# A change to a kernel

A Trainium2 kernel in raw Bass. Each change is traced through the code before it is run; then its result is given, and at the end why.

## The inputs

From the reference program:

~~~python
kernel_name = 'mk_decoder_postln_d2_seqx_r4_39d455'
~~~

The reference program's inputs, by name, type and shape:

~~~text
x: float32 [8, 256, 256]
ctx_768: float32 [8, 77, 192]
L0_attn_W_in: float32 [1024, 256]
L0_attn_conv_w: float32 [512, 4]
L0_attn_conv_b: float32 [512]
L0_attn_W_xproj: float32 [544, 512]
L0_attn_D: float32 [512]
L0_attn_W_out: float32 [256, 512]
L0_xattn_Wq: float32 [256, 1024]
L0_xattn_Wk: float32 [192, 1024]
L0_xattn_Wv: float32 [192, 1024]
L0_xattn_Wo: float32 [1024, 256]
L0_xattn_bo: float32 [256]
L0_ffn_w12: float32 [8, 512, 256]
L0_ffn_w3: float32 [8, 256, 256]
L0_ffn_shared_w1: float32 [1024, 256]
L0_ffn_shared_w2: float32 [1024, 256]
L0_ffn_shared_w3: float32 [256, 1024]
L0_ffn_router_w: float32 [8, 256]
L0_ffn_expert_bias: float32 [8]
L1_attn_w_qkv: float32 [768, 256]
L1_attn_w_out: float32 [256, 256]
L1_attn_b_out: float32 [256]
L1_xattn_Wq: float32 [256, 1024]
L1_xattn_Wk: float32 [192, 1024]
L1_xattn_Wv: float32 [192, 1024]
L1_xattn_Wo: float32 [1024, 256]
L1_xattn_bo: float32 [256]
L1_ffn_g_info: float32 [12, 2, 256]
L1_ffn_W_qkv: float32 [256, 768]
L1_ffn_W_proj: float32 [256, 256]
L1_ffn_b_proj: float32 [256]
~~~

## The kernel

This version passes the check below. Parts that the changes do not touch are left out, as marked.

~~~python
from contextlib import ExitStack
from itertools import chain
import numpy as np
import concourse.bass as bass
from concourse import mybir
F32 = mybir.dt.float32
F32R = mybir.dt.float32r
BF16 = mybir.dt.bfloat16
F16 = mybir.dt.float16
U32 = mybir.dt.uint32
LIFT = float(10 * np.log(2.0))
ALU = mybir.AluOpType
# ... lines 13 to 15 left out
P = 128
B, S, D, CK, CD = 8, 256, 256, 77, 192
# ... lines 18 to 22 left out
A = slice(None)
# ... lines 24 to 31 left out
NS = 4
NU = NE + NS
NT = 23
# ... lines 35 to 38 left out
    at, out = 0, {}
# ... lines 40 to 48 left out
PC, NC_ = places(LAYC)
class Signal:
    def __init__(self, sem, steps):
        self.sem, self.n = sem, 0
        self.value = {s: k + 1 for k, s in enumerate(steps)}
    def at(self, *step):
        return self.sem, self.value[step]
    def up(self, *step):
        self.n += 1
        assert self.value[step] == self.n, (step, self.n)
        return self.sem
# ... lines 60 to 67 left out
def cols(t, *idx):
    return tuple(v[idx] for v in t)
def mm3(pe, o, l, r, start, stop):
    pe.matmul(o, l[0], r[0], start=start, stop=False)
    pe.matmul(o, l[0], r[1], start=False, stop=False)
    return pe.matmul(o, l[1], r[0], start=False, stop=stop)
# ... lines 74 to 94 left out
def together(gens):
    for _ in beside(gens):
        pass
def program(nc, x_in, ctx_in, w0_in, w0f_in, wu_in, wr_in, w1_in, w1f_in, const_in, out, keep, xs, ys):
    es = ExitStack()
    with es:
        def sb(name, n, dt=F32, scope=es):
            return scope.enter_context(nc.sbuf_tensor(name, [P, n], dt))
        def sem(name):
            return es.enter_context(nc.semaphore(name))
        def weights(name, n, scope):
            with ExitStack() as first:
                raw_ = sb(name + "raw", n, F32, first)
            lo = sb(name + "l", n, F32R, scope)
# ... lines 109 to 114 left out
        ident, ones = part(cst, PC, "ident"), part(cst, PC, "ones")
        ropec, ropes = part(cst, PC, "ropec", 2), part(cst, PC, "ropes", 2)
        tri = part(cst, PC, "tri", 8)
        vm, vmi, mhalf, lift = (part(cst, PC, n) for n in ("vm", "vmi", "half", "lift"))
        upper, k256, iota = (part(cst, PC, n) for n in ("upper", "k256", "iota"))
        streams = []
        for i in range(2):
# ... lines 122 to 124 left out
            st.ps = es.enter_context(nc.psum_tensor(f"ps{i}", [P, 2048], F32))
# ... lines 126 to 132 left out
        def bank(st, i, n=512):
            return st.ps[:, 512 * i:512 * i + n]
        def pair(st, i):
            return st.ps[:, 1024 * i:1024 * (i + 1)]
# ... lines 137 to 144 left out
        w1f = sb("w1f", N1F, F32, phw)
        ph2 = ExitStack()
        for st in streams:
            st.m[2] = sb(f"m2{st.i}", 1024, F32, ph2)
            with ExitStack() as after:
                room = sb(f"room{st.i}", 2048, F32, after)
            st.r[2] = sb(f"r2{st.i}", 2048, F32R, ph2)
            st.room = room
        xTall = tuple(sb(f"xTall{i}", 4096, F32R, ph2)[:, :].rearrange("p (k n) -> p k n", k=2) for i in range(2))
        rt = sb("rt", 1024, F32, ph2)
# ... lines 155 to 166 left out
        d_cst, d_ctx, d_w0f, d_kv, d_wr, d_w1f, d_w1, d_wp, d_out = (
            sem(f"d_{n}") for n in ("cst", "ctx", "w0f", "kv", "wr", "w1f", "w1", "wp", "out"))
# ... lines 169 to 175 stand in the diff
        d_kp = [sem(f"d_kp{i}") for i in range(2)]
        LN = ["add", "bs0", "bs1", "ba", "ln"]
# ... lines 178 to 180 left out
        w0_lo_p = Signal(sem("w0_lo_p"), [(n,) for n in W0[2:]])
        ctx_pad = Signal(sem("ctx_pad"), [("pad",)])
# ... lines 183 to 192 stand in the diff
        pick = Signal(sem("choose"), [(k,) for k in range(12)])
        pick_pe = Signal(sem("choose_pe"), [("rows",), ("all",)])
# ... lines 195 to 239 left out
        MOE = [(n, k) for n in range(NS) for k in range(2)]
# ... lines 241 to 248 left out
        def moe_dve(i):
# ... lines 250 to 261 left out
        r_act = Signal(sem("r_act"), [("w", 0), ("xT", 0), ("xT", 1), ("w", 1), ("w", 2), *routed(("silu", 0), ("hi", 0), ("xT", 2), ("w", 3))])
        r_dve = Signal(sem("r_dve"), [("w", 0), ("xT", 0), ("xT", 1), ("w", 1), ("w", 2), *routed(("h", 0), ("lo", 0), ("xT", 2), ("y", -1), ("w", 3)), ("y", NT - 1)])
        r_pool = Signal(sem("r_pool"), [("w", j) for j in TILES])
        for st in streams:
            i, bs = st.i, st.batches
# ... lines 267 to 289 left out
            st.nm_pool = Signal(sem(f"nm_pool{i}"), [("zero",)])
# ... lines 291 to 363 left out
        ext, ext2, den, tmp16, tmpb = (small[:, a:b] for a, b in ((144, 146), (146, 148), (148, 149), (149, 165), (165, 181)))
        gsq = small[:, 192:448]
# ... lines 366 to 374 stand in the diff
        xc = w1f[:, :]
        xsv, ysv = (t.rearrange("(j p k) d -> j p (k d)", p=P, k=2) for t in (xs, ys))
        xtl, xtr = (v.rearrange("p k n -> p (k n)") for v in xTall)
        ruw = [uw[0], (xtl[:, 0:UW], xtl[:, UW:2 * UW]), (xtr[:, 0:UW], xtr[:, UW:2 * UW]), uw[1]]
        ruw = [tuple(w[:, :] for w in u) for u in ruw]
        rraw = [raw[:, 0:UW], raw[:, UW:2 * UW], streams[0].room[:, 0:UW]]
        rx = [rt[:, 0:512], rt[:, 512:1024], streams[0].room[:, UW:2048]]
# ... lines 382 to 389 stand in the diff
            return k2(room[:, 0:12]), k2(room[:, 12:16]), room[:, 16:18]
        def n_room(st):
            return small[:, 448 + 18 * st.i:466 + 18 * st.i]
# ... lines 393 to 399 left out
        def last_moe(eng):
            eng.wait_ge(*r_pe.at("dn", NT - 1))
            for st in streams:
                eng.wait_ge(*st.n_dve.at(st.batches[0], "ln"))
            eng.wait_ge(*w1s["lo"].at("wp"))
# ... lines 405 to 415 left out
        def _(sp):
# ... lines 417 to 430 left out
            load0("wo")
            sp.wait_ge(*zeroed.at("zero"))
            xz = xs.rearrange("(p r) d -> p r d", p=P)
            for a in (0, 23):
                sp.dma_start(xz[:, a:a + 23, :], zero.unsqueeze(1).to_broadcast([P, 23, 256])).then_inc(d_zero, 16)
            last_x0(sp)
            sp.dma_start(wr[:, :], wr_in).then_inc(d_wr, 16)
            def fetch(n):
                i, u = n % 2, NE + n
                if n > 1:
                    sp.wait_ge(*unit["lo"].at(n - 2))
# ... lines 442 to 448 left out
            sp.wait_ge(*gate_dve.at("idx"))
            def fetch_of(j):
                e = sp.value_load(expert[0:1, j:j + 1], min_val=0, max_val=NE - 1)
                if j < 2:
                    sp.wait_ge(*unit["lo"].at(2 + j))
                elif j == 2:
                    sp.wait_ge(*streams[0].moe_pe.at(NS - 1, 1, "dn"))
                else:
                    sp.wait_ge(*r_pool.at("w", j - 3))
                    sp.wait_ge(*r_dve.at("w", j - 3))
                sp.dma_start(rraw[j % 3], wu_in[:, bass.ds(e * UW, UW)]).then_inc(d_u[j % 3], 16)
            def tokens_of(j):
                if j > 2:
                    sp.wait_ge(*r_pe.at("xT", j - 3))
                sp.dma_start(rx[j % 3], xsv[j]).then_inc(d_xs[j % 3], 16)
            def store_of(j):
                sp.wait_ge(*r_dve.at("y", j))
                sp.dma_start(ysv[j], ry[j % 2]).then_inc(d_ys[j % 2], 16)
            fetch_of(0)
            fetch_of(1)
# ... lines 469 to 485 stand in the diff
                for st in streams:
                    b = st.batches[n]
                    sp.wait_ge(*st.q_act.at(b, "c2"))
# ... lines 489 to 508 left out
        def _(pe):
            def tp(o, i, n=128):
                return pe.transpose(o, i, ident[0:n, 0:n])
# ... lines 512 to 676 left out
            def route(st):
                for b in st.batches:
                    if b >= 2:
                        pe.wait_ge(*st.moe_dve.at(b - 2, "xT"))
                    turn_x(st, b, st.moe_pe)
                    yield
            together([route(st) for st in streams])
# ... lines 684 to 706 stand in the diff
                hr = tuple(k2(st.r[2][:, 1024 * i:1024 * (i + 1)]) for i in range(2))
                dn = tuple(k2(w[:, 1024:1536]) for w in uw[n % 2])
                pe.wait_ge(*st.moe_dve.at(n, k, "lo"))
                for t in range(4):
                    for c in range(2):
                        m = mm3(pe, pair(st, pr)[:, 256 * t:256 * (t + 1)], cols(hr, A, c, slice(128 * t, 128 * (t + 1))), cols(dn, A, c), c == 0, c == 1)
                m.then_inc(st.moe_pe.up(n, k, "dn"), 1)
            def moe(st):
# ... lines 715 to 733 stand in the diff
                            m = mm3(pe, bank(st, 2 * pr + c % 2), cols(up, A, q, slice(128 * c, 128 * (c + 1))),
                                    tuple(w[:, q, 512 * half:512 * (half + 1)] for w in xTall), q == 0, q == 1)
                        if c == 1:
# ... lines 737 to 751 stand in the diff
                    for k in range(2):
                        t = tp(bank(st, 0)[:, c * 256 + k * 128:c * 256 + (k + 1) * 128], rx[j % 3][:, 256 * k + 128 * c:256 * k + 128 * (c + 1)])
                t.then_inc(r_pe.up("xT", j), 1)
            def up_of(j):
                st = streams[j % 2]
                up = tuple(k2(w[:, 0:1024]) for w in ruw[j % 4])
                pe.wait_ge(*r_dve.at("xT", j))
                pe.wait_ge(*r_dve.at("w", j))
                pe.wait_ge(*r_pool.at("w", j))
                for i, h in enumerate(("h1", "h2")):
                    if j < 2 and i == 0:
                        pe.wait_ge(*st.moe_act.at(NS - 1, 1, "silu"))
# ... lines 764 to 770 stand in the diff
                    m.then_inc(r_pe.up(h, j), 1)
            def down_of(j):
                st = streams[j % 2]
                dn = tuple(k2(w[:, 1024:1536]) for w in ruw[j % 4])
                hr = tuple(k2(v) for v in rh[j % 2])
                pe.wait_ge(*r_dve.at("lo", j))
                if j > 1:
                    pe.wait_ge(*r_dve.at("y", j - 2))
# ... lines 779 to 785 left out
            for j in TILES:
                up_of(j)
                if j + 2 < NT:
                    turn_tokens(j + 2)
                if j:
# ... lines 791 to 797 stand in the diff
                for j in range(2):
                    for k in range(2):
                        mm3(pe, bank(st, 2 + j), cols(xT, A, k, slice(j * 128, (j + 1) * 128)), cols(w, A, k, slice(0, 512)), k == 0, k == 1)
# ... lines 801 to 858 left out
            def a1(st, b):
                v, sig, act_, dve_ = a_views(st), st.a_pe, st.a_act, st.a_dve
                pe.wait_ge(*st.n_dve.at(b, "ln"))
                turn_x(st, b, sig)
# ... lines 863 to 868 stand in the diff
                pe.wait_ge(*st.a_pool.at(b, "z"))
                pe.wait_ge(*act_.at(b, "va"))
                turn_heads(pair(st, 0), v, 16, G4, [0])
                turn_heads(pair(st, 1), v, 0, [0, 1], [0])
                yield
                pe.wait_ge(*dve_.at(b, "t1"))
                turn_heads(pair(st, 0), v, 16, G4, [1]).then_inc(sig.up(b, "tk"), 1)
                turn_heads(pair(st, 1), v, 0, [0, 1], [1])
                turn_heads(pair(st, 1), v, 0, [2, 3], [0, 1]).then_inc(sig.up(b, "tq"), 1)
# ... lines 878 to 885 left out
                turn_out(st, b, v, sig)
                yield
# ... lines 888 to 893 stand in the diff
                yield
            def fq(st, b):
# ... lines 896 to 911 left out
            pe.wait_ge(*pick.at(3))
            tp(top[0:2, 0:128], ext).then_inc(pick_pe.up("rows"), 1)
# ... lines 914 to 991 left out
        def _(act):
            def copy(o, i):
                return act.activation(o, i, ACT.Copy)
# ... lines 995 to 1092 left out
            copy(rwr[0][:, :], part(wr, PR, "rw")).then_inc(rw["hi"].up("rw"), 1)
            def split_unit(n):
# ... lines 1095 to 1099 left out
                copy(uw[i][0][:, :], raw[:, UW * i:UW * (i + 1)]).then_inc(unit["hi"].up(n), 1)
            split_unit(0)
            split_unit(1)
            def route(st):
                for b in st.batches:
# ... lines 1105 to 1114 stand in the diff
                if j == 0:
                    for st in streams:
                        act.wait_ge(*st.moe_pe.at(2, 1, "dn"))
                elif j == 3:
                    for st in streams:
                        act.wait_ge(*st.moe_pe.at(3, 1, "dn"))
                elif j > 3:
                    act.wait_ge(*r_pe.at("dn", j - 4))
                copy(ruw[j % 4][0], rraw[r]).then_inc(r_act.up("w", j), 1)
            def turned_tokens(j):
# ... lines 1125 to 1127 left out
                copy(rxT[j % 2][0], k2(bank(streams[j % 2], 0))).then_inc(r_act.up("xT", j), 1)
            def moe(st):
                hf = st.m[2][:, 0:1024]
                for turn, (n, k) in enumerate(MOE):
                    if st.i == 1 and k == 0 and 0 < n < NS - 1:
                        split_unit(n + 1)
# ... lines 1134 to 1147 stand in the diff
                yield
            def weights1():
# ... lines 1150 to 1152 left out
                for n, a in enumerate(range(0, N1, 960)):
                    copy(w1[0][:, a:a + 960], w1_raw[:, a:a + 960]).then_inc(w1s["hi"].up(a), 1)
# ... lines 1155 to 1157 left out
                copy(wp[0][:, :], wp_raw[:, :]).then_inc(w1s["hi"].up("wp"), 1)
                yield
            together([*[moe(st) for st in streams], weights1()])
            turned_tokens(1)
            split_of(1)
            split_of(2)
            for j in TILES:
# ... lines 1165 to 1180 stand in the diff
                    split_of(j + 3)
            last_moe(act)
            act.wait_ge(d_w1f, 16)
            def attend(st, b, v, sig, pe_):
                for c in range(4):
                    yield
                    act.wait_ge(*pe_.at(b, f"s{c}"))
                    act.activation(v.P, st.ps[:, :], ACT.Exp, scale=0.25).then_inc(sig.up(b, f"e{c}"), 1)
            def turned_heads(st, b, o, i, sig, pe_, step):
                act.wait_ge(*pe_.at(b, "t" + step[1:]))
                copy(o.rearrange("p c n -> p (c n)"), pair(st, i)).then_inc(sig.up(b, step), 1)
            def project_out(st, b, v, sig, pe_):
                act.wait_ge(*pe_.at(b, "oT"))
                copy(v.oT[0], k2(bank(st, 2))).then_inc(sig.up(b, "oT"), 1)
            def a1(st, b):
# ... lines 1196 to 1200 left out
                copy(v.va[:, :, :, 0:16], bank(st, 1).rearrange("p (k h n) -> p k h n", k=2, h=16)).then_inc(sig.up(b, "va"), 1)
# ... lines 1202 to 1275 left out
        def _(dve):
            def tt(o, a, b_, op):
                return dve.tensor_tensor(o, a, b_, op)
            def ts(o, a, s1, s2, op0, op1=None):
                if op1 is None:
                    return dve.tensor_scalar(o, a, s1, None, op0)
                return dve.tensor_scalar(o, a, s1, s2, op0, op1)
            def stt(o, a, s, b_, op0, op1):
                return dve.scalar_tensor_tensor(out=o, in0=a, scalar=s, in1=b_, op0=op0, op1=op1)
            def reduce(o, i, op, **kw):
                return dve.tensor_reduce(o, i, AX.X, op, **kw)
# ... lines 1287 to 1289 left out
            def layernorm(st, b, sig, pool_, ps=None, room=None):
                xb = xb_of(b)
                s6, mv, rs = ln_room(st, room)
                if ps is not None:
                    tt(xb, ps, xb, ALU.add).then_inc(sig.up(b, "add"), 1)
                    yield
                    dve.wait_ge(*sig.at(b, "add"))
                for j in range(2):
                    dve.bn_stats(s6[:, j, :], xb[:, j, :]).then_inc(sig.up(b, f"bs{j}"), 1)
                for j in range(2):
                    yield
                    dve.wait_ge(*sig.at(b, f"bs{j}"))
                    g = dve.bn_aggr(mv[:, j, :], s6[:, j, :])
                g.then_inc(sig.up(b, "ba"), 1)
                yield
                dve.wait_ge(*pool_.at(b, "rs"))
                for j in range(2):
                    n = ts(xb[:, j, :], xb[:, j, :], mv[:, j, 0:1], rs[:, j:j + 1], ALU.subtract, ALU.mult)
                n.then_inc(sig.up(b, "ln"), 1)
# ... lines 1309 to 1421 left out
            dve.wait_ge(*rw["hi"].at("rw"))
            tt(rwr[1][:, :], part(wr, PR, "rw"), rwr[0][:, :].bitcast(F32), ALU.subtract).then_inc(rw["lo"].up("rw"), 1)
# ... lines 1424 to 1428 left out
            def routed_add(st, b):
                dve.wait_ge(d_g[st.i], 16 * 4 * (b // 2 + 1))
                for e, step in enumerate(("ga", "gb")):
                    if e:
# ... lines 1433 to 1443 stand in the diff
                r = dve.tensor_copy(xc[:, 512 * t:512 * (t + 1)], xres[:, 512 * t:512 * (t + 1)])
            r.then_inc(gate_dve.up("x"), 1)
# ... lines 1446 to 1505 stand in the diff
                dve.wait_ge(*st.moe_pe.at(n, k, "dn"))
                if turn > 1:
                    dve.wait_ge(*st.moe_dve.at(*MOE[turn - 2], "acc"))
# ... lines 1509 to 1511 left out
                r.then_inc(st.moe_dve.up(n, k, "acc"), 1)
            def split_of(j):
                dve.wait_ge(*r_act.at("w", j))
                tt(ruw[j % 4][1][:, 1024:], rraw[j % 3][:, 1024:], ruw[j % 4][0][:, 1024:].bitcast(F32), ALU.subtract).then_inc(r_dve.up("w", j), 1)
            def turned_tokens(j):
                dve.wait_ge(*r_act.at("xT", j))
                tt(rxT[j % 2][1], k2(bank(streams[j % 2], 0)), rxT[j % 2][0].bitcast(F32), ALU.subtract).then_inc(r_dve.up("xT", j), 1)
# ... lines 1519 to 1539 stand in the diff
            split_of(1)
            down(streams[1], len(MOE) - 1)
            split_of(2)
            def outputs_of(j):
                dve.wait_ge(*r_pe.at("dn", j))
                if j > 1:
                    dve.wait_ge(d_ys[j % 2], 16 * (j // 2))
                dve.tensor_copy(ry[j % 2], bank(streams[j % 2], 3)).then_inc(r_dve.up("y", j), 1)
            for j in TILES:
# ... lines 1549 to 1565 stand in the diff
            tt(gsq, gvec, gvec, ALU.mult).then_inc(gsum.up("sq"), 1)
            dve.wait_ge(*gsum.at("sq"))
            reduce(gg, gsq.rearrange("p (h n) -> p h n", h=16), ALU.add).then_inc(gsum.up("gg"), 1)
            def maxima_of(st, b, v, sig, pe_):
                dve.wait_ge(*st.nm_pool.at("zero"))
# ... lines 1571 to 1576 left out
                tt(v.qT, v.qT, bank(st, 1)[:, 0:256].unsqueeze(1).to_broadcast([P, 4, 256]), ALU.add).then_inc(sig.up(b, "T2"), 1)
# ... lines 1578 to 1777 left out
        def _(pool):
# ... lines 1779 to 1787 left out
            def layernorm(st, b, dve_, sig, room=None):
                s6, mv, rs = ln_room(st, room)
                yield
                pool.wait_ge(*dve_.at(b, "ba"))
                pool.tensor_scalar(rs, mv[:, :, 1], EPS, None, ALU.add).then_inc(sig.up(b, "ve"), 1)
                yield
                pool.wait_ge(*sig.at(b, "ve"))
                pool.tensor_tensor(rs, rs, mhalf[:, 0:2], ALU.pow).then_inc(sig.up(b, "rs"), 1)
                yield
# ... lines 1797 to 1838 left out
            def split_unit(n):
                i = n % 2
                pool.wait_ge(*unit["hi"].at(n))
                pool.tensor_tensor(uw[i][1][:, :], raw[:, UW * i:UW * (i + 1)], uw[i][0][:, :].bitcast(F32), ALU.subtract).then_inc(unit["lo"].up(n), 1)
# ... lines 1843 to 1845 left out
            def weights1(*pieces):
                for n in pieces:
                    a = W1P[n]
                    pool.wait_ge(*w1s["hi"].at(a))
                    pool.tensor_tensor(w1[1][:, a:a + 960], w1_raw[:, a:a + 960], w1[0][:, a:a + 960].bitcast(F32), ALU.subtract).then_inc(w1s["lo"].up(a), 1)
            def scatter(tiles):
                for t in tiles:
                    for e in range(2):
                        pool.indirect_dma_start(xs, bass.IndirectOffsetOnAxis(ap=row[:, 16 * e + t:16 * e + t + 1], axis=0), xc[:, 256 * t:256 * (t + 1)], None).then_inc(d_sc, 16)
            def split_of(j):
                pool.wait_ge(*r_act.at("w", j))
                pool.tensor_tensor(ruw[j % 4][1][:, 0:1024], rraw[j % 3][:, 0:1024], ruw[j % 4][0][:, 0:1024].bitcast(F32), ALU.subtract).then_inc(r_pool.up("w", j), 1)
            pool.wait_ge(d_zero, 2 * 16)
            pool.wait_ge(*gate_dve.at("idx"))
            scatter(range(0, 4))
            split_unit(2)
            scatter(range(4, 8))
            weights1(0, 1)
# ... lines 1864 to 1867 left out
            weights1(3, 4, 5, 6)
            split_of(0)
# ... lines 1870 to 1891 stand in the diff
            def a1(st, b):
                sig = st.a_pool
# ... lines 1894 to 1896 left out
                if b + 2 < B:
                    pool.wait_ge(*st.n_dve.at(b, "gb"))
# ... lines 1899 to 1983 left out
def kernel(**inputs):
# ... lines 1985 to 2004 left out
    up = np.concatenate([w12, s12], 0).transpose(2, 0, 1, 3).reshape(P, NU, 1024)
# ... lines 2006 to 2010 left out
    w1f = np.concatenate([kv(a["L1_xattn_Wk"], a["L1_xattn_Wv"]), all_rows(a["L1_attn_b_out"]), all_rows(a["L1_xattn_bo"]),
# ... lines 2012 to 2028 left out
~~~

## The check

Each version is built for the chip and then run in the instruction-level simulator with its race detector on. The run must end, and the outputs must be finite and agree with the reference within bounds. A version can fail by a data race, a semaphore race, a deadlock, NaN or inf, wrong values, a read of memory that it has not written, or a refusal by the build. The simulator fills memory that was never written with NaN and refuses most reads of bytes that still belong to an earlier tile.

## Change 1, to the kernel above

~~~diff
--- before.py
+++ after.py
@@ -169,7 +169,7 @@
         d_x = [sem(f"d_x{i}") for i in range(2)]
         d_w0 = {n: sem(f"d_{n}") for n in P0}
         d_u = [sem(f"d_u{i}") for i in range(3)]
-        d_zero, d_sc = sem("d_zero"), sem("d_sc")
+        d_zero, d_sc, d_w1g = sem("d_zero"), sem("d_sc"), sem("d_w1g")
         d_xs = [sem(f"d_xs{i}") for i in range(3)]
         d_ys, d_g = ([sem(f"d_{n}{i}") for i in range(2)] for n in ("ys", "g"))
         d_raw = [sem(f"d_raw{i}") for i in range(2)]
@@ -183,10 +183,10 @@
         rw = {e: Signal(sem(f"rw_{e}"), [("rw",)]) for e in ("hi", "lo")}
         unit = {e: Signal(sem(f"unit_{e}"), [(n,) for n in range(NS)]) for e in ("hi", "lo")}
         zeroed = Signal(sem("zeroed"), [("zero",)])
-        gate_pe = Signal(sem("gate_pe"), [("sc", 0), ("sc", 1), ("slots",)])
-        gate_act = Signal(sem("gate_act"), [("th", 0), ("th", 1)])
-        gate_dve = Signal(sem("gate_dve"), [("x",), ("sc",), ("v",), *[(f"{w}{q}",) for q in range(4) for w in ("c", "t", "a", "r")], ("M",),
-                                            *[(w,) for w in ("cp", "gt", "nt", "bf", "ex", "bs", "slot", "pick", "sum", "idx")]])
+        gate_pe = Signal(sem("gate_pe"), [*[("sc", q) for q in range(4)], ("turned",), ("slots",)])
+        gate_act = Signal(sem("gate_act"), [("th", q) for q in range(4)])
+        gate_dve = Signal(sem("gate_dve"), [("x",), ("sc",), ("v",), *[(f"{w}{q}",) for q in range(4) for w in ("c", "t", "a", "r")], ("M",), ("four",),
+                                            *[(w,) for w in ("cp", "gt", "nt", "n1", "n2", "bf", "ex", "en", "e2", "bs", "slot", "late", "pick", "sum", "wrap", "idx")]])
         W1A = [*range(0, N1, 960), "wp"]
         w1s = {e: Signal(sem(f"w1_{e}"), [(a,) for a in W1A]) for e in ("hi", "lo")}
         gsum = Signal(sem("guide"), [("sq",), ("gg",)])
@@ -366,9 +366,11 @@
         rw2 = tuple(k2(v[:, :]) for v in rwr)
         score, biased, rank, chosen = (rt[:, a:a + 128] for a in (0, 128, 256, 384))
         counts, slot, picked = rt[:, 512:648], rt[:, 648:776], rt[:, 776:904]
-        over, ntiles, ahead, ends, base = rt[:, 904:968], rt[:, 968:976], rt[:, 976:984], rt[:, 984:992], rt[:, 992:1000]
-        cmp1, cmp2, before_ = streams[0].sm[:, 32:288], streams[1].sm[:, 32:288], streams[0].sm[:, 32:32 + 8 * NT]
-        gateAB, slotAB, tile_e = streams[0].sm[:, 384:416], streams[0].sm[:, 416:448], streams[0].sm[:, 288:288 + NT]
+        ntiles, two, ahead, ends, base, step = rt[:, 904:912], rt[:, 912:928], rt[:, 928:944], rt[:, 944:960], rt[:, 960:968], rt[:, 968:976]
+        fours = rt[:, 976:1008]
+        cmp1, cmp2, passed = streams[0].sm[:, 32:288], streams[1].sm[:, 32:288], streams[0].sm[:, 16:16 + 16 * NT]
+        gateAB, slotAB, tile_e, wrap = streams[0].sm[:, 384:416], streams[0].sm[:, 416:448], streams[1].sm[:, 288:288 + NT], streams[1].sm[:, 320:320 + NT]
+        late = streams[1].sm[:, 32:160]
         row = streams[1].sm[:, 384:416].bitcast(U32)
         expert = streams[1].sm[:, 416:416 + NT].bitcast(U32)
         zero = small[:, 192:448]
@@ -382,8 +384,9 @@
         rxT = [tuple(k2(v[:, 3072 + 512 * i:3584 + 512 * i]) for i in range(2)) for v in (xtl, xtr)]
         rh = [tuple(streams[1].r[2][:, 1024 * s + 512 * i:1024 * s + 512 * (i + 1)] for i in range(2)) for s in range(2)]
         rhf, ry = ([s.m[2][:, a:a + 512] for s in streams] for a in (0, 512))
-        def g_rows(st):
-            return [[st.m[3][:, 7168 + 512 * e + 256 * j:7424 + 512 * e + 256 * j] for j in range(2)] for e in range(2)]
+        def g_rows(st, b):
+            room = w1f[:, 1024 * b:1024 * b + 1024] if b < 2 else st.m[3][:, 7168:8192]
+            return [[room[:, 512 * e + 256 * j:512 * e + 256 * j + 256] for j in range(2)] for e in range(2)]
         wao, wfq, wfp = pair_of(w1, P1, "wqkv", 2), pair_of(w1, P1, "fqkv", 2), pair_of(wp, {"p": (0, 512)}, "p", 2)
         def ln_room(st, room=None):
             room = st.sm if room is None else room
@@ -469,17 +472,22 @@
             sp.wait_ge(d_sc, 32 * 16)
             tokens_of(0)
             tokens_of(1)
-            sp.dma_start(w1f[:, :], w1f_in).then_inc(d_w1f, 16)
+            sp.dma_start(w1f[:, 2048:], w1f_in[:, 2048:]).then_inc(d_w1f, 16)
             fetch_of(2)
             tokens_of(2)
             fetch_of(3)
+            tokens_of(3)
+            fetch_of(4)
+            tokens_of(4)
             for j in TILES:
                 if j:
                     store_of(j - 1)
-                if j + 3 < NT:
-                    tokens_of(j + 3)
-                if j + 4 < NT:
-                    fetch_of(j + 4)
+                if j + 5 < NT:
+                    tokens_of(j + 5)
+                    fetch_of(j + 5)
+            for st in streams:
+                sp.wait_ge(*st.n_dve.at(st.i, "gb"))
+            sp.dma_start(w1f[:, 0:2048], w1f_in[:, 0:2048]).then_inc(d_w1g, 16)
             store_of(NT - 1)
             last_moe(sp)
             for n in range(4):
@@ -684,23 +692,28 @@
             for st in streams:
                 pe.wait_ge(*st.moe_dve.at(st.batches[-1], "xT"))
             pe.wait_ge(*rw["lo"].at("rw"))
-            for st in streams:
-                for n, b in enumerate(st.batches):
-                    for j in range(2):
-                        for k in range(2):
-                            m = mm3(pe, bank(st, 3)[:, 16 * n + 8 * j:16 * n + 8 * j + 8],
-                                    tuple(w[:, k, 256 * b + 128 * j:256 * b + 128 * (j + 1)] for w in xTall), cols(rw2, A, k), k == 0, k == 1)
-                m.then_inc(gate_pe.up("sc", st.i), 1)
+            for q in range(4):
+                for k in range(2):
+                    m = mm3(pe, bank(streams[q // 2], 2 + q % 2)[0:8, :], cols(rw2, A, k), tuple(w[:, k, 512 * q:512 * (q + 1)] for w in xTall), k == 0, k == 1)
+                m.then_inc(gate_pe.up("sc", q), 1)
+            def turn_scores():
+                for t in range(16):
+                    if t % 4 == 0:
+                        pe.wait_ge(*gate_act.at("th", t // 4))
+                    m = tp(bank(streams[1], 3)[:, 8 * t:8 * t + 8], streams[t // 8].m[2][0:8, 128 * (t % 8):128 * (t % 8 + 1)], 8)
+                m.then_inc(gate_pe.up("turned"), 1)
             def slots_of():
-                o = bank(streams[0], 1)
-                pe.wait_ge(*streams[0].moe_act.at(*MOE[0], "silu"))
-                pe.wait_ge(*streams[0].moe_dve.at(*MOE[0], "h"))
-                pe.wait_ge(*gate_dve.at("M"))
+                o = bank(streams[1], 3)
+                og = o[:, 0:128].rearrange("p (g i e) -> p g i e", g=4, i=4)
+                cg = chosen.rearrange("p (g i e) -> p g i e", g=4, i=4)
+                pe.wait_ge(*gate_dve.at("four"))
                 pe.matmul(o[:, 0:128], upper, chosen, start=True, stop=False)
-                for t in range(15):
-                    m = pe.matmul(o[:, 8 * t + 8:128], ones, chosen[:, 8 * t:8 * t + 8].unsqueeze(1).to_broadcast([P, 15 - t, 8]), start=False, stop=t == 14)
-                for t in range(16):
-                    m = pe.matmul(o[:, 128:136], ones, chosen[:, 8 * t:8 * t + 8], start=t == 0, stop=t == 15)
+                for i in range(3):
+                    pe.matmul(og[:, :, i + 1:4, :], ones, cg[:, :, i:i + 1, :].to_broadcast([P, 4, 3 - i, 8]), start=False, stop=False)
+                for g in range(3):
+                    pe.matmul(o[:, 32 * g + 32:128], ones, fours[:, 8 * g:8 * g + 8].unsqueeze(1).to_broadcast([P, 12 - 4 * g, 8]), start=False, stop=g == 2)
+                for g in range(4):
+                    m = pe.matmul(o[:, 128:136], ones, fours[:, 8 * g:8 * g + 8], start=g == 0, stop=g == 3)
                 m.then_inc(gate_pe.up("slots"), 1)
             def down(st, n, k, turn):
                 pr = (turn) % 2
@@ -715,19 +728,23 @@
                 prev = None
                 for turn, (n, k) in enumerate(MOE):
                     half = st.i + 2 * k
-                    if turn == 1 and st.i == 0:
-                        pe.wait_ge(*gate_dve.at("cp"))
                     if prev is not None:
                         down(st, *prev)
+                    if turn == 1 and st.i == 1:
+                        slots_of()
                     a, b_ = turn % 2, 1 - turn % 2
                     up = tuple(k2(w[:, 0:1024]) for w in uw[n % 2])
                     pe.wait_ge(*unit["lo"].at(n))
                     for c in range(4):
                         pr = a if c < 2 else b_
                         if c == 0 and turn:
-                            pe.wait_ge(*st.moe_dve.at(*MOE[turn - 1], "h"))
-                        elif c == 2 and turn == 0:
-                            pe.wait_ge(*gate_act.at("th", st.i))
+                            pe.wait_ge(*st.moe_dve.at(*MOE[turn - 1], "lo"))
+                        elif c == 1 and turn == 1 and st.i == 1:
+                            pe.wait_ge(*gate_dve.at("cp"))
+                        elif c >= 2 and turn == 0:
+                            pe.wait_ge(*gate_act.at("th", 2 * st.i + c % 2))
+                            if c == 3 and st.i == 1:
+                                pe.wait_ge(*gate_dve.at("sc"))
                         elif c == 2:
                             pe.wait_ge(*st.moe_dve.at(*prev[0:2], "acc"))
                         for q in range(2):
@@ -737,15 +754,15 @@
                             m.then_inc(st.moe_pe.up(n, k, "h1"), 1)
                     m.then_inc(st.moe_pe.up(n, k, "h2"), 1)
                     prev = (n, k, a)
-                    if turn == 0 and st.i == 1:
-                        slots_of()
+                    if turn == 0 and st.i == 0:
+                        turn_scores()
                     yield
             together([moe(st) for st in streams])
             def turn_tokens(j):
                 st = streams[j % 2]
                 pe.wait_ge(d_xs[j % 3], 16 * (j // 3 + 1))
                 if j < 2:
-                    pe.wait_ge(*st.moe_dve.at(NS - 1, 1, "h"))
+                    pe.wait_ge(*st.moe_dve.at(NS - 1, 1, "lo"))
                 else:
                     pe.wait_ge(*r_dve.at("xT", j - 2))
                 for c in range(2):
@@ -764,7 +781,7 @@
                     elif j < 2:
                         pe.wait_ge(*st.moe_dve.at(NS - 1, 1, "acc"))
                     elif i == 0:
-                        pe.wait_ge(*r_dve.at("h", j - 2))
+                        pe.wait_ge(*r_dve.at("lo", j - 2))
                     for c in range(2):
                         for q in range(2):
                             m = mm3(pe, bank(st, 1 + i)[:, 256 * c:256 * (c + 1)], cols(up, A, q, slice(256 * i + 128 * c, 256 * i + 128 * (c + 1))), cols(rxT[j % 2], A, q), q == 0, q == 1)
@@ -791,7 +808,6 @@
                     down_of(j - 1)
             down_of(NT - 1)
             last_moe(pe)
-            pe.wait_ge(d_w1f, 16)
             def qkv(st, b, w, sig, dve_):
                 xT = xT_of(st, 3)
                 pe.wait_ge(*dve_.at(b, "xT"))
@@ -863,6 +879,8 @@
                 yield
                 if b >= 2:
                     pe.wait_ge(*st.q_act.at(b - 2, "c2"))
+                else:
+                    pe.wait_ge(*r_dve.at("y", NT - 1))
                 qkv(st, b, wao, sig, dve_)
                 yield
                 pe.wait_ge(*dve_.at(b, "t0"))
@@ -888,6 +906,9 @@
                 pe.wait_ge(*dve_.at(b, "on"))
                 turn_o(st, b, v, sig)
                 yield
+                if b < 2:
+                    pe.wait_ge(d_w1g, 16)
+                    pe.wait_ge(d_w1f, 16)
                 values(st, b, 1, bank(st, 0), 0)
                 yield
                 yield from project_out(st, b, v, pair_of(w1, P1, "wao", 2), sig, dve_, bank(st, 1))
@@ -1105,10 +1126,9 @@
                     turned_x(st, b, xTall[0][:, :, 256 * b:256 * (b + 1)], st.moe_pe, st.moe_act)
                     yield
             together([route(st) for st in streams])
-            for st in streams:
-                act.wait_ge(*gate_pe.at("sc", st.i))
-                act.activation(score.rearrange("p (n s c) -> p n s c", n=4, s=2)[:, :, st.i, :], bank(st, 3)[:, 0:64].rearrange("p (n c) -> p n c", n=4),
-                               ACT.Tanh, scale=0.5).then_inc(gate_act.up("th", st.i), 1)
+            for q in range(4):
+                act.wait_ge(*gate_pe.at("sc", q))
+                act.activation(streams[q // 2].m[2][0:8, 512 * (q % 2):512 * (q % 2) + 512], bank(streams[q // 2], 2 + q % 2)[0:8, :], ACT.Tanh, scale=0.5).then_inc(gate_act.up("th", q), 1)
             def split_of(j):
                 r = j % 3
                 act.wait_ge(d_u[r], 16 * (j // 3 + 1 + (2 if r < 2 else 0)))
@@ -1134,14 +1154,16 @@
                     a = turn % 2
                     act.wait_ge(*st.moe_pe.at(n, k, "h1"))
                     if turn:
-                        act.wait_ge(*st.moe_dve.at(*MOE[turn - 1], "lo"))
+                        act.wait_ge(*st.moe_dve.at(*MOE[turn - 1], "h"))
+                    else:
+                        act.wait_ge(*gate_pe.at("turned"))
                     act.activation(hf, pair(st, a), ACT.Silu).then_inc(st.moe_act.up(n, k, "silu"), 1)
                     if turn == 7 and st.i == 1:
                         turned_tokens(0)
                     act.wait_ge(*st.moe_dve.at(n, k, "h"))
                     if turn:
                         act.wait_ge(*st.moe_pe.at(*MOE[turn - 1], "dn"))
-                    copy(st.r[2][:, 0:1024], hf).then_inc(st.moe_act.up(n, k, "hi"), 1)
+                    copy(st.r[2][:, 0:1024], pair(st, 1 - a)).then_inc(st.moe_act.up(n, k, "hi"), 1)
                     if turn == 6 and st.i == 1:
                         split_of(0)
                     yield
@@ -1165,16 +1187,16 @@
                 s = j % 2
                 act.wait_ge(*r_pe.at("h1", j))
                 if j < 2:
-                    act.wait_ge(*streams[s].moe_dve.at(NS - 1, 1, "lo"))
+                    act.wait_ge(*streams[s].moe_dve.at(NS - 1, 1, "h"))
                 else:
-                    act.wait_ge(*r_dve.at("lo", j - 2))
+                    act.wait_ge(*r_dve.at("h", j - 2))
                 act.activation(rhf[s], bank(streams[s], 1), ACT.Silu).then_inc(r_act.up("silu", j), 1)
                 act.wait_ge(*r_dve.at("h", j))
                 if j < 2:
                     act.wait_ge(*streams[1].moe_pe.at(NS - 1, 1, "dn"))
                 else:
                     act.wait_ge(*r_pe.at("dn", j - 2))
-                copy(rh[s][0], rhf[s]).then_inc(r_act.up("hi", j), 1)
+                copy(rh[s][0], bank(streams[s], 2)).then_inc(r_act.up("hi", j), 1)
                 if j + 2 < NT:
                     turned_tokens(j + 2)
                 if j + 3 < NT:
@@ -1433,11 +1455,12 @@
                         dve.wait_ge(*st.n_dve.at(b, "ga"))
                     for j in range(2):
                         t = 2 * b + j
-                        r = stt(x[:, t, :], g_rows(st)[e][j], gateAB[:, 16 * e + t:16 * e + t + 1], x[:, t, :], ALU.mult, ALU.add)
+                        r = stt(x[:, t, :], g_rows(st, b)[e][j], gateAB[:, 16 * e + t:16 * e + t + 1], x[:, t, :], ALU.mult, ALU.add)
                     r.then_inc(st.n_dve.up(b, step), 1)
                 dve.wait_ge(*st.n_dve.at(b, "gb"))
             def norm_only(st, b):
-                routed_add(st, b)
+                if b >= 2:
+                    routed_add(st, b)
                 yield from layernorm(st, b, st.n_dve, st.n_pool, room=n_room(st))
                 yield
             for t in range(8):
@@ -1446,60 +1469,81 @@
             rb = part(wr, PR, "rb")
             def te(v):
                 return v.rearrange("p (t e) -> p t e", e=8)
-            for st in streams:
-                dve.wait_ge(*gate_act.at("th", st.i))
-            ts(score, score, 0.5, 0.5, ALU.mult, ALU.add).then_inc(gate_dve.up("sc"), 1)
+            dve.wait_ge(*gate_pe.at("turned"))
+            ts(score, bank(streams[1], 3)[:, 0:128], 0.5, 0.5, ALU.mult, ALU.add).then_inc(gate_dve.up("sc"), 1)
             dve.wait_ge(*gate_dve.at("sc"))
             tt(te(biased), te(score), rb.unsqueeze(1).to_broadcast([P, 16, 8]), ALU.add).then_inc(gate_dve.up("v"), 1)
             dve.wait_ge(*gate_dve.at("v"))
             c1, c2 = (c.rearrange("p (t e f) -> p t e f", t=4, e=8) for c in (cmp1, cmp2))
-            for q in range(4):
-                v = te(biased)[:, 4 * q:4 * q + 4, :]
-                mine, other = v.unsqueeze(3).to_broadcast([P, 4, 8, 8]), v.unsqueeze(2).to_broadcast([P, 4, 8, 8])
-                if q:
-                    dve.wait_ge(*gate_dve.at(f"r{q - 1}"))
-                tt(c2, other, mine, ALU.is_equal).then_inc(gate_dve.up(f"c{q}"), 1)
-                tt(c1, other, mine, ALU.is_gt)
-                dve.wait_ge(*gate_dve.at(f"c{q}"))
-                tt(c2, c2, tri.unsqueeze(1).to_broadcast([P, 4, 8, 8]), ALU.mult).then_inc(gate_dve.up(f"t{q}"), 1)
-                dve.wait_ge(*gate_dve.at(f"t{q}"))
-                tt(cmp1, cmp1, cmp2, ALU.add).then_inc(gate_dve.up(f"a{q}"), 1)
-                dve.wait_ge(*gate_dve.at(f"a{q}"))
-                reduce(rank[:, 32 * q:32 * q + 32], cmp1.rearrange("p (a f) -> p a f", f=8), ALU.add).then_inc(gate_dve.up(f"r{q}"), 1)
-            dve.wait_ge(*gate_dve.at("r3"))
-            ts(chosen, rank, 2.0, None, ALU.is_lt).then_inc(gate_dve.up("M"), 1)
+            def gates(qs):
+                for q in qs:
+                    v = te(biased)[:, 4 * q:4 * q + 4, :]
+                    mine, other = v.unsqueeze(3).to_broadcast([P, 4, 8, 8]), v.unsqueeze(2).to_broadcast([P, 4, 8, 8])
+                    if q:
+                        dve.wait_ge(*gate_dve.at(f"r{q - 1}"))
+                    tt(c2, other, mine, ALU.is_equal).then_inc(gate_dve.up(f"c{q}"), 1)
+                    tt(c1, other, mine, ALU.is_gt)
+                    dve.wait_ge(*gate_dve.at(f"c{q}"))
+                    tt(c2, c2, tri.unsqueeze(1).to_broadcast([P, 4, 8, 8]), ALU.mult).then_inc(gate_dve.up(f"t{q}"), 1)
+                    dve.wait_ge(*gate_dve.at(f"t{q}"))
+                    tt(cmp1, cmp1, cmp2, ALU.add).then_inc(gate_dve.up(f"a{q}"), 1)
+                    dve.wait_ge(*gate_dve.at(f"a{q}"))
+                    reduce(rank[:, 32 * q:32 * q + 32], cmp1.rearrange("p (a f) -> p a f", f=8), ALU.add).then_inc(gate_dve.up(f"r{q}"), 1)
+            def choose():
+                dve.wait_ge(*gate_dve.at("r3"))
+                ts(chosen, rank, 2.0, None, ALU.is_lt).then_inc(gate_dve.up("M"), 1)
+                dve.wait_ge(*gate_dve.at("M"))
+                reduce(fours.rearrange("p (g e) -> p g e", g=4), chosen.rearrange("p (g i e) -> p g e i", g=4, i=4), ALU.add).then_inc(gate_dve.up("four"), 1)
             def slots():
                 sig = gate_dve
                 dve.wait_ge(*gate_pe.at("slots"))
-                dve.tensor_copy(counts, bank(streams[0], 1)[:, 0:136]).then_inc(sig.up("cp"), 1)
+                dve.tensor_copy(counts, bank(streams[1], 3)[:, 0:136]).then_inc(sig.up("cp"), 1)
                 dve.wait_ge(*sig.at("cp"))
+                over, parts = picked[:, 0:64], picked
                 tt(te(over), counts[:, 128:136].unsqueeze(2).to_broadcast([P, 8, 8]), k256.unsqueeze(1).to_broadcast([P, 8, 8]), ALU.is_gt).then_inc(sig.up("gt"), 1)
                 dve.wait_ge(*sig.at("gt"))
                 reduce(ntiles, te(over), ALU.add).then_inc(sig.up("nt"), 1)
                 dve.wait_ge(*sig.at("nt"))
-                tt(te(over), tri, ntiles.unsqueeze(1).to_broadcast([P, 8, 8]), ALU.mult).then_inc(sig.up("bf"), 1)
+                ts(two[:, 0:8], ntiles, 2.0, None, ALU.min).then_inc(sig.up("n1"), 1)
+                dve.wait_ge(*sig.at("n1"))
+                tt(two[:, 8:16], ntiles, two[:, 0:8], ALU.subtract).then_inc(sig.up("n2"), 1)
+                dve.wait_ge(*sig.at("n2"))
+                tt(parts.rearrange("p (s e f) -> p s e f", s=2, e=8), tri.unsqueeze(1).to_broadcast([P, 2, 8, 8]),
+                   two.rearrange("p (s f) -> p s f", s=2).unsqueeze(2).to_broadcast([P, 2, 8, 8]), ALU.mult).then_inc(sig.up("bf"), 1)
                 dve.wait_ge(*sig.at("bf"))
-                reduce(ahead, te(over), ALU.add).then_inc(sig.up("ex"), 1)
+                reduce(ahead, te(parts), ALU.add).then_inc(sig.up("ex"), 1)
                 dve.wait_ge(*sig.at("ex"))
-                tt(ends, ahead, ntiles, ALU.add)
-                ts(base, ahead, 256.0, -1.0, ALU.mult, ALU.add).then_inc(sig.up("bs"), 1)
+                tt(ends, ahead, two, ALU.add).then_inc(sig.up("en"), 1)
+                dve.wait_ge(*sig.at("en"))
+                ts(ahead[:, 8:16], ahead[:, 8:16], ends[:, 7:8], None, ALU.add)
+                ts(ends[:, 8:16], ends[:, 8:16], ends[:, 7:8], None, ALU.add)
+                ts(base, ahead[:, 0:8], 256.0, -1.0, ALU.mult, ALU.add).then_inc(sig.up("e2"), 1)
+                dve.wait_ge(*sig.at("e2"))
+                tt(step, ahead[:, 8:16], ahead[:, 0:8], ALU.subtract)
+                tt(passed.rearrange("p (t e) -> p t e", e=16), ends.unsqueeze(1).to_broadcast([P, NT, 16]), iota.unsqueeze(2).to_broadcast([P, NT, 16]), ALU.is_le).then_inc(sig.up("bs"), 1)
                 dve.wait_ge(*sig.at("bs"))
-                tt(te(slot), te(counts[:, 0:128]), base.unsqueeze(1).to_broadcast([P, 16, 8]), ALU.add)
-                tt(te(before_), ends.unsqueeze(1).to_broadcast([P, NT, 8]), iota.unsqueeze(2).to_broadcast([P, NT, 8]), ALU.is_le).then_inc(sig.up("slot"), 1)
+                ts(step, step, 256.0, -512.0, ALU.mult, ALU.add)
+                tt(te(slot), te(counts[:, 0:128]), base.unsqueeze(1).to_broadcast([P, 16, 8]), ALU.add).then_inc(sig.up("slot"), 1)
                 dve.wait_ge(*sig.at("slot"))
+                stt(te(late), te(counts[:, 0:128]), 512.0, step.unsqueeze(1).to_broadcast([P, 16, 8]), ALU.is_gt, ALU.mult)
+                reduce(tile_e, passed.rearrange("p (t e) -> p t e", e=16), ALU.add).then_inc(sig.up("late"), 1)
+                dve.wait_ge(*sig.at("late"))
+                tt(slot, slot, late, ALU.add)
+                ts(wrap, tile_e, 8.0, -8.0, ALU.is_ge, ALU.mult)
+                stt(biased, rank, 0.0, score, ALU.is_equal, ALU.mult)
+                stt(late, rank, 1.0, score, ALU.is_equal, ALU.mult).then_inc(sig.up("pick"), 1)
+                dve.wait_ge(*sig.at("pick"))
                 stt(picked, rank, 0.0, slot, ALU.is_equal, ALU.mult)
                 stt(chosen, rank, 1.0, slot, ALU.is_equal, ALU.mult)
-                stt(biased, rank, 0.0, score, ALU.is_equal, ALU.mult)
-                stt(counts[:, 0:128], rank, 1.0, score, ALU.is_equal, ALU.mult).then_inc(sig.up("pick"), 1)
-                dve.wait_ge(*sig.at("pick"))
+                tt(tile_e, tile_e, wrap, ALU.add)
+                reduce(gateAB[:, 0:16], te(biased), ALU.add)
+                reduce(gateAB[:, 16:32], te(late), ALU.add).then_inc(sig.up("sum"), 1)
+                dve.wait_ge(*sig.at("sum"))
                 reduce(slotAB[:, 0:16], te(picked), ALU.add)
                 reduce(slotAB[:, 16:32], te(chosen), ALU.add)
-                reduce(gateAB[:, 0:16], te(biased), ALU.add)
-                reduce(gateAB[:, 16:32], te(counts[:, 0:128]), ALU.add)
-                reduce(tile_e, te(before_), ALU.add).then_inc(sig.up("sum"), 1)
-                dve.wait_ge(*sig.at("sum"))
-                dve.tensor_copy(row, slotAB)
-                ts(expert, tile_e, 7.0, None, ALU.min).then_inc(sig.up("idx"), 1)
+                ts(expert, tile_e, 7.0, None, ALU.min).then_inc(sig.up("wrap"), 1)
+                dve.wait_ge(*sig.at("wrap"))
+                dve.tensor_copy(row, slotAB).then_inc(sig.up("idx"), 1)
             def down(st, turn):
                 n, k = MOE[turn]
                 half, pr = st.i + 2 * k, turn % 2
@@ -1519,21 +1563,25 @@
             def moe(st):
                 hf = st.m[2][:, 0:1024]
                 for turn, (n, k) in enumerate(MOE):
+                    if turn == 1 and st.i == 1:
+                        slots()
                     if turn:
                         down(st, turn - 1)
                     b_ = 1 - turn % 2
                     dve.wait_ge(*st.moe_pe.at(n, k, "h2"))
                     dve.wait_ge(*st.moe_act.at(n, k, "silu"))
-                    tt(hf, hf, pair(st, b_), ALU.mult).then_inc(st.moe_dve.up(n, k, "h"), 1)
+                    tt(pair(st, b_), hf, pair(st, b_), ALU.mult).then_inc(st.moe_dve.up(n, k, "h"), 1)
                     if turn == 7 and st.i == 1:
                         turned_tokens(0)
                     dve.wait_ge(*st.moe_act.at(n, k, "hi"))
-                    tt(st.r[2][:, 1024:2048], hf, st.r[2][:, 0:1024].bitcast(F32), ALU.subtract).then_inc(st.moe_dve.up(n, k, "lo"), 1)
+                    tt(st.r[2][:, 1024:2048], pair(st, b_), st.r[2][:, 0:1024].bitcast(F32), ALU.subtract).then_inc(st.moe_dve.up(n, k, "lo"), 1)
                     if turn == 6 and st.i == 1:
                         split_of(0)
-                    if turn == 0 and st.i == 1:
-                        slots()
-                    yield
+                    if turn == 0 and st.i == 0:
+                        gates((2, 3))
+                        choose()
+                    yield
+            gates((0, 1))
             together([moe(st) for st in streams])
             down(streams[0], len(MOE) - 1)
             turned_tokens(1)
@@ -1549,17 +1597,21 @@
                 s = j % 2
                 dve.wait_ge(*r_pe.at("h2", j))
                 dve.wait_ge(*r_act.at("silu", j))
-                tt(rhf[s], rhf[s], bank(streams[s], 2), ALU.mult).then_inc(r_dve.up("h", j), 1)
+                tt(bank(streams[s], 2), rhf[s], bank(streams[s], 2), ALU.mult).then_inc(r_dve.up("h", j), 1)
                 dve.wait_ge(*r_act.at("hi", j))
-                tt(rh[s][1], rhf[s], rh[s][0].bitcast(F32), ALU.subtract).then_inc(r_dve.up("lo", j), 1)
+                tt(rh[s][1], bank(streams[s], 2), rh[s][0].bitcast(F32), ALU.subtract).then_inc(r_dve.up("lo", j), 1)
                 if j + 2 < NT:
                     turned_tokens(j + 2)
                 if j:
                     outputs_of(j - 1)
                 if j + 3 < NT:
                     split_of(j + 3)
+                if j == NT - 3:
+                    routed_add(streams[0], 0)
+                elif j == NT - 2:
+                    routed_add(streams[1], 1)
+            together([norm_only(st, st.batches[0]) for st in streams])
             outputs_of(NT - 1)
-            together([norm_only(st, st.batches[0]) for st in streams])
             last_moe(dve)
             dve.wait_ge(d_w1f, 16)
             gvec = part(w1f, P1F, "g")
@@ -1870,22 +1922,26 @@
             weights1(7)
             pool.wait_ge(*w1s["hi"].at("wp"))
             pool.tensor_tensor(wp[1][:, :], wp_raw[:, :], wp[0][:, :].bitcast(F32), ALU.subtract).then_inc(w1s["lo"].up("wp"), 1)
-            for j in range(1, NT):
-                split_of(j)
             def gather(st, b):
                 for e in range(2):
                     for j in range(2):
                         k = 16 * e + 2 * b + j
-                        pool.indirect_dma_start(g_rows(st)[e][j], None, ys, bass.IndirectOffsetOnAxis(ap=row[:, k:k + 1], axis=0)).then_inc(d_g[st.i], 16)
+                        pool.indirect_dma_start(g_rows(st, b)[e][j], None, ys, bass.IndirectOffsetOnAxis(ap=row[:, k:k + 1], axis=0)).then_inc(d_g[st.i], 16)
+            for j in range(1, NT):
+                split_of(j)
+                if j == NT - 4:
+                    for i in range(2):
+                        pool.wait_ge(d_ys[i], 16 * 8)
+                    gather(streams[0], 0)
+                elif j == NT - 3:
+                    gather(streams[1], 1)
+            def norm_only(st, b):
+                yield from layernorm(st, b, st.n_dve, st.n_pool, n_room(st))
+                yield
+            together([norm_only(st, st.batches[0]) for st in streams])
+            last_moe(pool)
             for i in range(2):
                 pool.wait_ge(d_ys[i], 16 * ((NT + 1 - i) // 2))
-            for st in streams:
-                gather(st, st.batches[0])
-            def norm_only(st, b):
-                yield from layernorm(st, b, st.n_dve, st.n_pool, n_room(st))
-                yield
-            together([norm_only(st, st.batches[0]) for st in streams])
-            last_moe(pool)
             pool.wait_ge(d_w1f, 16)
             for st in streams:
                 pool.memset(st.sm[:, 128:384], 0.0).then_inc(st.nm_pool.up("zero"), 1)
~~~

### Trace

**Step 1, hunks in order.**
- Semaphores: `d_w1g` is added.
- `gate_pe`, `gate_act` and `gate_dve` get new step lists: four `sc`, `turned`, four `th`, `four`, and others.
- Views: `two`, `step`, `fours`, `passed`, `late` and `wrap` in `rt` and `sm`. `g_rows` puts batches 0 and 1 in `w1f[:, 0:2048]`.
- SP: the `w1f` load is split at column 2048, and token and expert fetches run five ahead.
- PE: scores become [8, 512] outputs in banks 2 and 3 of both streams. `turn_scores` is new, `slots_of` moves to stream 1 bank 3, and several waits change from "h" to "lo".
- ACT: Tanh goes to `m[2][0:8]`. The "hi" copy reads PSUM.
- DVE: h is written to PSUM, the gate work is split, slots are ordered two tiles per expert first, and `routed_add` for batches 0 and 1 runs inside the tile loop.
- Pool: gathers for batches 0 and 1 are issued inside the split loop.

**Step 2, score matmuls.** For q = 0..3 the outputs are `bank(streams[q // 2], 2 + q % 2)[0:8, :]`: s0 bank 2, s0 bank 3, s1 bank 2, s1 bank 3. Each is 512 fp32, which is one bank. PE first waits `st.moe_dve.at(st.batches[-1], "xT")` for both streams, so DVE's last read of the turned x comes before. The lhsT is [128, 8] and the rhs [128, 512], so the shapes agree. Each q raises `("sc", q)`, and the counts 1 to 4 match the list.

**Step 3, Tanh on ACT.** ACT waits `gate_pe.at("sc", q)`, reads the bank of q, writes `streams[q // 2].m[2][0:8, 512 * (q % 2):...]`, and raises `("th", q)` to value q + 1. For q = 3 the read is of s1 bank 3, partitions 0 to 7, columns 0 to 511, and it finishes when `gate_act` reaches 4.

**Step 4, `turn_scores`.** The writes are
`m = tp(bank(streams[1], 3)[:, 8 * t:8 * t + 8], streams[t // 8].m[2][0:8, ...], 8)`, with
`if t % 4 == 0: pe.wait_ge(*gate_act.at("th", t // 4))`.
- Trip t = 0: waits value 1, reads s0 `m[2]` columns 0:128, writes s1 bank 3, partitions 0:128, columns 0:8.
- Trip t = 8: waits value 3, reads s1 `m[2]` columns 0:128, writes columns 64:72.
- Trip t = 12: waits value 4, writes columns 96:104.

The sources are right: t // 4 names the q that holds those 512 tokens. The destination raises a question: s1 bank 3 is also the bank of q = 3's scores, and Tanh q = 3 reads partitions 0:8 there. Does anything before t = 0 wait for value 4?

**Step 5, what PE has waited for before t = 0.** The call sits after stream 0's turn 0: `if turn == 0 and st.i == 0: turn_scores()`, before that stream's `yield`. In that turn PE waits `unit["lo"].at(0)`. At c = 2 and c = 3 it waits `gate_act.at("th", 2 * st.i + c % 2)`, which is th 0 and th 1, value 2 at most. The waits on th 2 and th 3 in stream 1's turn 0 come after, as does stream 1's wait on `("sc",)`.

`unit["lo"]` 0 is raised by Pool after `unit["hi"]` 0, and ACT raises that in `split_unit(0)`, ahead of the Tanh loop, so it says nothing about th 3. Pool's call of `split_unit(0)` is in left-out lines, but the printed wait is only on "hi".

So trips 0 to 11 need `gate_act` at 1, 2 and 3, and write columns 0:96 of s1 bank 3, while ACT's Tanh q = 3 reads those bytes and is ordered only against value 4. No printed semaphore orders the two. PE's own order puts the q = 3 matmul before, but the reader is ACT. The Trainium skill's PSUM page adds that a TensorE write and a ScalarE read in one bank and quadrant at once are a collision, and must be guarded by bank and quadrant.

In time, the six c = 3 matmuls may let ACT finish first, so values can come out right. The order is still missing.

**Step 6, does `turned` or the DVE side cover it?** `turned` is raised at t = 15, after th 3, so DVE's read of `bank(streams[1], 3)[:, 0:128]` and ACT's silu overwrite of `m[2]` are ordered. Neither acts backwards on t = 0.

**Step 7, later use of the bank.** Stream 1 turn 0, c = 3, writes s1 bank 3 after th 3 and `("sc",)`, so DVE has read it. `slots_of` runs at turn 1 after `down`, which waits "lo" of (0, 0), so h in s1 pair 1 has been read by ACT's "hi" and by DVE. Turn 1, c = 1, rewrites bank 3 after `cp`. These close.

**Step 8, h in PSUM.** `tt(pair(st, b_), hf, pair(st, b_), ALU.mult)` has one PSUM tensor input, and the "lo" subtraction has one too. PE's next write of that pair waits "lo", and DVE raises "lo" after ACT's "hi". ACT's next silu waits "h", since `hf` is last read there. These close.

**Step 9, early gathers.** `d_ys[i] >= 128` means eight stores of each parity. `outputs_of` waits for the earlier store of its parity before refilling `ry`, so these are tiles 0 to 15. Batches 0 and 1 are the first 512 tokens, so their position in any expert is at most 512, in its first two tiles, and those number at most 16. The rows are stored. `w1f[:, 0:2048]` was read by the scatters; SP waited `d_sc` at 512 before the token loads that lead to those stores.

**Step 10, `w1f` split.** The second load waits both "gb". PE waits `d_w1g` before `values` for b < 2. DVE's `gvec` waits only `d_w1f`; whether "g" lies past column 2048 is in left-out layout lines and is not settled here.

**Step 11, SP progress.** `fetch_of(4)` waits the splits of tile 1, done before DVE's tile loop and early in Pool's. In the loop, `tokens_of(j + 5)` waits `xT` j + 2, which PE raises in trip j; `fetch_of(j + 5)` waits `w` j + 2, which DVE raises in trip j - 1. SP's "gb" waits precede `store_of(NT - 1)`, while `routed_add` falls in trips 20 and 21. No cycle shows.

**Step 12, weighing.** The fault of steps 4 and 5 is met early, holds on every schedule as a missing order, and sits in fully printed lines. The "g" column is only possible and comes later. The forecast is that the race detector reports the transposes into stream 1 bank 3 against Tanh q = 3.

Verdict before the run: it fails with a data race (chance of passing: 8 in 100).

### Result

The version failed with a data race.

~~~text
PsumBankConflict: PSUM bank conflict (core 0): PE WRITE(ps1) and the earlier Activation READ(ps1) both use PSUM bank 7, partitions 0-31, and nothing orders them: the earlier instruction is Activation instruction #221 and engine PE is only synchronized with Activation instructions through #219.
Prior Instruction I-11496 : ACT Activation wait:S[gate_pe]>=4 out=[dt.float32@m21_set+512:[[1024, 8], [1, 512]]] in=[dt.float32@ps1_set+1536:[[2048, 8], [1, 512]], 0, 0.5, 0] func=ActivationFunctionType.Tanh  update:S[gate_act]++1
Current Instruction I-3662 :  PE Matmult wait:S[gate_act]>=1 out=[dt.float32@ps1_set+1536:[[2048, 128], [1, 8]]] in=[dt.float32@cst_set:[[608, 8], [1, 8]], dt.float32@m20_set:[[1024, 8], [1, 128]]] start_tensor_calc=True stop_tensor_calc=True is_transpose=True tile_size=(32, 128) tile_position=(0, 0) 
~~~

## Trying a fix

Step 5 found this. The prior Activation, waiting `gate_pe` >= 4, is Tanh q = 3 reading `ps1` bank 3 (bank 7 in the message); the current `Matmult`, waiting `gate_act` >= 1, is trip t = 0. The first transpose must wait `("th", 3)`, which includes the other three.

~~~diff
--- before.py
+++ after.py
@@ -699,6 +699,6 @@
             def turn_scores():
                 for t in range(16):
-                    if t % 4 == 0:
-                        pe.wait_ge(*gate_act.at("th", t // 4))
+                    if t == 0:
+                        pe.wait_ge(*gate_act.at("th", 3))
                     m = tp(bank(streams[1], 3)[:, 8 * t:8 * t + 8], streams[t // 8].m[2][0:8, 128 * (t % 8):128 * (t % 8 + 1)], 8)
                 m.then_inc(gate_pe.up("turned"), 1)
~~~

At `gate_act` 4, all four Tanh reads and their writes to `m[2]` are finished, so every transpose has its source and a free bank. No cycle arises: PE issues all four score groups earlier, and ACT runs the Tanh loop before any silu. No count or space changes. The remaining risk is a fault hidden so far: the place of "g" in the split `w1f`, the early gathers from `ys`, or a bank used in left-out lines. Chance of passing: 77 in 100.

The patched version failed with a data race.

~~~text
RaceCondition: Single-core race (core 0)
WRITE(sm1) without proper synchronization with prior op READ(sm1) which is DVE instruction #623, but this WRITE is only synchronized with DVE instructions through #622.
Prior Instruction I-13830 : DVE TensorTensor wait:S[gate_dve]>=33 out=[dt.float32@rt_set+648:[[1024, 128], [1, 128]]] in=[dt.float32@rt_set+648:[[1024, 128], [1, 128]], dt.float32@sm1_set+32:[[448, 128], [1, 128]]] op=AluOpType.add 
Current Instruction I-13833 : DVE TensorScalarPtr out=[dt.float32@sm1_set+32:[[448, 128], [1, 128]]] in=[dt.float32@rt_set+256:[[1024, 128], [1, 128]], 1, dt.float32@rt_set:[[1024, 128], [1, 128]]] op0=AluOpType.is_equal reverse0=False op1=AluOpType.mult reverse1=False apply_transpose=False is_tensor_scalar_addr=False is_scalar_tensor_tensor=True is_tensor_tensor_scan=False negate_second_output=False  update:S[gate_dve]++1
~~~

### A second try, on top of the first

The first fault is gone; one that it hid shows. The prior DVE #623, waiting `gate_dve` >= 33 (`late`), is `tt(slot, slot, late, ALU.add)`, which reads `sm1` columns 32:160. Three instructions on, `stt(late, rank, 1.0, score, ...)` overwrites those columns, with no wait in between; DVE is synchronized only through #622, the last before that read. The change moved this product from `counts[:, 0:128]` into `late`. A repair can use another room or another step. `counts[:, 0:128]` is free: its last reader is the `stt` with 512.0, followed by the `reduce` that raises `late`, which DVE has waited for. So it needs no new count. The reduce into `gateAB[:, 16:32]` must follow. The other reused views, `picked`, `chosen`, `biased`, `tile_e` and `passed`, have waits between last read and overwrite.

~~~diff
--- before.py
+++ after.py
@@ -1532,5 +1532,5 @@
                 ts(wrap, tile_e, 8.0, -8.0, ALU.is_ge, ALU.mult)
                 stt(biased, rank, 0.0, score, ALU.is_equal, ALU.mult)
-                stt(late, rank, 1.0, score, ALU.is_equal, ALU.mult).then_inc(sig.up("pick"), 1)
+                stt(counts[:, 0:128], rank, 1.0, score, ALU.is_equal, ALU.mult).then_inc(sig.up("pick"), 1)
                 dve.wait_ge(*sig.at("pick"))
                 stt(picked, rank, 0.0, slot, ALU.is_equal, ALU.mult)
@@ -1538,5 +1538,5 @@
                 tt(tile_e, tile_e, wrap, ALU.add)
                 reduce(gateAB[:, 0:16], te(biased), ALU.add)
-                reduce(gateAB[:, 16:32], te(late), ALU.add).then_inc(sig.up("sum"), 1)
+                reduce(gateAB[:, 16:32], te(counts[:, 0:128]), ALU.add).then_inc(sig.up("sum"), 1)
                 dve.wait_ge(*sig.at("sum"))
                 reduce(slotAB[:, 0:16], te(picked), ALU.add)
~~~

`late` is now written once and read once, while the second gate product goes where the kernel before the change kept it. DVE waits `pick` before the reduce, and the tokens that later cover `rt` come after `idx`, so `counts` stays whole. Step counts and space are unchanged. What remains open lies later: the split `w1f` and the place of "g", the early gathers, and banks at the start of the attention. Chance of passing: 72 in 100.

The patched version passed the check.

The run confirms that both races are gone; the patched version was not run on a chip. Both patches cure: `turn_scores` waits for all four Tanh reads, and the second gate product no longer overwrites `late`. The first gives up the overlap of the earlier transposes with the later Tanh reads, which sharing the bank rules out anyway. The change's new order of tiles and early gathers stay.

## Why change 1 failed

A PSUM write by TensorE must be ordered after another engine's last read of that bank and quadrant; the Trainium skill's PSUM page calls an overlap `PSUM_COLLISION`, and it can corrupt the read. So a chip is exposed; whether the two overlap in time there is not run. Before the change the Tanh results went straight to `score`, with no transposes into this bank, and the next PE writes there waited `gate_act`.

The second fault has its own rule, which the race detector applied: on DVE too, an instruction that overwrites a view which an earlier DVE instruction read, and does not itself read that view, needs a wait or an explicit drain that covers the last read. Before the change that product went into `counts[:, 0:128]`, whose last read the preceding wait covered. That this second pair goes wrong on a chip is not shown: both run on DVE in program order, with two instructions between them.

The trace in hindsight. Step 5 decided the first failure: its bound on what PE had waited for before t = 0 agrees with the message. The second fault was missed. Step 1 lists `late` among the new views, but no step followed its reuse in `slots`, where the product for rank 1 overwrites it.

Step 10 left the place of the "g" columns open; the patched version passes with that wait as the change wrote it, though the layout lines remain left out. The remark in step 5 that ACT may finish first in time is not run. The unprinted Pool call of `split_unit(0)` did not carry the verdict.

To carry over. When a change writes a PSUM bank that still holds an input of another engine, check that the first write is ordered after that engine's last read of that bank and quadrant, and not only after the step that produced the write's own source. When it reuses a scratch view, check the same for the view's last read, even on one engine.
